# Second layer norm's row statistics: taken window by window at the end of each graph window instead of in a separate pass

A Trainium2 kernel in raw Bass, reviewed for correctness before it was run.

## The reference

~~~python
import numpy as np
import jax
import jax.numpy as jnp
def _softmax(x, axis=-1):
    return jax.nn.softmax(x, axis=axis)
def _gelu(x):
    return jax.nn.gelu(x, approximate=True)
def _silu(x):
    return jax.nn.silu(x)
def _sigmoid(x):
    return jax.nn.sigmoid(x)
def _layernorm(x, axis=-1, eps=1e-05):
    m = jnp.mean(x, axis=axis, keepdims=True)
    v = jnp.var(x, axis=axis, keepdims=True)
    return (x - m) / jnp.sqrt(v + eps)
def _scatter_add(tgt, idx, src, axis=0):
    return tgt.at[idx].add(src)
def _segment_sum(src, seg, n):
    return jax.ops.segment_sum(src, seg, n)
kernel_name = 'mk_gps_d1_gnn_r8_d37a01'
def setup_inputs(seed: int=0):
    np.random.seed(seed)
    _w = jnp.asarray
    def _rec_inputs():
        import jax
        import jax.numpy as jnp
        _gk = jax.random.key(seed)
        x = -0.0003713 + 1 * jax.random.normal(jax.random.fold_in(_gk, 1), (6250, 256), jnp.float32)
        src = jax.random.randint(jax.random.fold_in(_gk, 2), (100000,), 0, 6250, jnp.int32)
        dst = jnp.minimum((6250 * jax.random.uniform(jax.random.fold_in(_gk, 3), (100000,)) ** 2.0).astype(jnp.int32), 49999)
        _o = jnp.argsort(dst, stable=True)
        src = src[_o]
        dst = dst[_o]
        return (x, src, dst)
    x, src, dst = _rec_inputs()
    def _L0_gnn_setup():
        import jax, jax.numpy as jnp
        import numpy as np
        N = 6250
        E = 200000
        F_IN = 256
        F_OUT = 256
        ALPHA = 0.2
        key = jax.random.key(seed)
        ks = jax.random.split(key, 7)
        x = jax.random.normal(ks[0], (N, F_IN), dtype=jnp.float32)
        row = jax.random.randint(ks[1], (E,), 0, N, dtype=jnp.int32)
        col = jax.random.randint(ks[2], (E,), 0, N, dtype=jnp.int32)
        W_w = jax.random.normal(ks[3], (F_IN, F_OUT), dtype=jnp.float32) / np.sqrt(F_IN).astype(np.float32)
        W_b = jax.random.normal(ks[4], (F_OUT,), dtype=jnp.float32) * 0.01
        a_w = jax.random.normal(ks[5], (2 * F_OUT,), dtype=jnp.float32) / np.sqrt(2 * F_OUT).astype(np.float32)
        a_b = jax.random.normal(ks[6], (1,), dtype=jnp.float32) * 0.01
        return {'x': x, 'W_w': W_w, 'W_b': W_b, 'a_w': a_w, 'a_b': a_b, 'row': row, 'col': col}
    _L0_gnn_all = _L0_gnn_setup()
    _L0_gnn_in = {k: v for k, v in _L0_gnn_all.items() if k in ('W_w', 'W_b', 'a_w', 'a_b')}
    del _L0_gnn_all
    def _L0_mix_setup():
        import jax, jax.numpy as jnp
        import numpy as np
        NUM_HEADS = 8
        key = jax.random.key(seed)
        ks = jax.random.split(key, 5)
        B, N, C = (8, 2048, 256)
        x = jax.random.normal(ks[0], (B, N, C), dtype=jnp.float32)
        Wq = jax.random.normal(ks[1], (C, C), dtype=jnp.float32) * 0.02
        Wkv = jax.random.normal(ks[2], (2 * C, C), dtype=jnp.float32) * 0.02
        Wproj = jax.random.normal(ks[3], (C, C), dtype=jnp.float32) * 0.02
        bproj = jnp.zeros((C,), dtype=jnp.float32)
        return {'x': x, 'Wq': Wq, 'Wkv': Wkv, 'Wproj': Wproj, 'bproj': bproj}
    _L0_mix_all = _L0_mix_setup()
    _L0_mix_in = {k: v for k, v in _L0_mix_all.items() if k in ('Wq', 'Wkv', 'Wproj', 'bproj')}
    del _L0_mix_all
    def _L0_ffn_setup():
        import jax, jax.numpy as jnp
        import numpy as np
        NUM_EXPERTS = 8
        TOP_K = 2
        B, S, D = (8, 1024, 256)
        def _moe(tokens, router_w, w1, b1, w2, b2):
            N = tokens.shape[0]
            E = router_w.shape[0]
            logits = tokens.astype(jnp.float32) @ router_w.astype(jnp.float32).T
            probs = jax.nn.softmax(logits, axis=-1)
            rw, re = jax.lax.top_k(probs, TOP_K)
            if TOP_K > 1:
                rw = rw / jnp.maximum(rw.sum(-1, keepdims=True), 1e-12)
            rw = rw.astype(tokens.dtype)
            combine = jnp.zeros((N, E), tokens.dtype).at[jnp.arange(N)[:, None], re].set(rw)
            out = tokens
            for e in range(E):
                h = jax.nn.gelu(tokens @ w1[e] + b1[e], approximate=False)
                y = h @ w2[e] + b2[e]
                out = out + combine[:, e:e + 1] * y
            return out
        key = jax.random.key(seed)
        ks = jax.random.split(key, 4)
        scale = 1.0 / np.sqrt(D).astype(np.float32)
        return {'input_embeddings': jax.random.normal(ks[0], (B, S, D), jnp.float32), 'router_w': jax.random.normal(ks[1], (NUM_EXPERTS, D), jnp.float32) * scale, 'w1': jax.random.normal(ks[2], (NUM_EXPERTS, D, D), jnp.float32) * scale, 'b1': jnp.zeros((NUM_EXPERTS, D), jnp.float32), 'w2': jax.random.normal(ks[3], (NUM_EXPERTS, D, D), jnp.float32) * scale, 'b2': jnp.zeros((NUM_EXPERTS, D), jnp.float32)}
    _L0_ffn_all = _L0_ffn_setup()
    _L0_ffn_in = {k: v for k, v in _L0_ffn_all.items() if k in ('router_w', 'w1', 'b1', 'w2', 'b2')}
    del _L0_ffn_all
    return {'x': x, 'src': src, 'dst': dst, 'L0_gnn_W_w': _L0_gnn_in['W_w'], 'L0_gnn_W_b': _L0_gnn_in['W_b'], 'L0_gnn_a_w': _L0_gnn_in['a_w'], 'L0_gnn_a_b': _L0_gnn_in['a_b'], 'L0_mix_Wq': _L0_mix_in['Wq'], 'L0_mix_Wkv': _L0_mix_in['Wkv'], 'L0_mix_Wproj': _L0_mix_in['Wproj'], 'L0_mix_bproj': _L0_mix_in['bproj'], 'L0_ffn_router_w': _L0_ffn_in['router_w'], 'L0_ffn_w1': _L0_ffn_in['w1'], 'L0_ffn_b1': _L0_ffn_in['b1'], 'L0_ffn_w2': _L0_ffn_in['w2'], 'L0_ffn_b2': _L0_ffn_in['b2']}
def reference(x, src, dst, L0_gnn_W_w, L0_gnn_W_b, L0_gnn_a_w, L0_gnn_a_b, L0_mix_Wq, L0_mix_Wkv, L0_mix_Wproj, L0_mix_bproj, L0_ffn_router_w, L0_ffn_w1, L0_ffn_b1, L0_ffn_w2, L0_ffn_b2):
    import jax
    import jax.numpy as jnp
    def _L0_gnn_ref(x, W_w, W_b, a_w, a_b, row, col):
        import jax, jax.numpy as jnp
        import numpy as np
        N = 6250
        E = 200000
        F_IN = 256
        F_OUT = 256
        ALPHA = 0.2
        Wh = x @ W_w + W_b
        f_dst_part = Wh @ a_w[:F_OUT]
        f_row_part = Wh @ a_w[F_OUT:]
        e = f_dst_part[col] + f_row_part[row] + a_b[0]
        e = jnp.where(e > 0, e, ALPHA * e)
        m = jax.ops.segment_max(e, row, num_segments=N)
        ex = jnp.exp(e - m[row])
        denom = jax.ops.segment_sum(ex, row, num_segments=N)
        att = ex / denom[row]
        h_prime = jax.ops.segment_sum(att[:, None] * Wh[col], row, num_segments=N)
        return jax.nn.relu(h_prime)
    def _L0_mix_ref(x, Wq, Wkv, Wproj, bproj):
        import jax, jax.numpy as jnp
        import numpy as np
        NUM_HEADS = 8
        B, N, C = x.shape
        h = NUM_HEADS
        d = C // h
        q = jnp.einsum('bnc,oc->bno', x, Wq).reshape(B, N, h, d).transpose(0, 2, 1, 3)
        kv = jnp.einsum('bnc,oc->bno', x, Wkv).reshape(B, N, 2, h, d)
        k = kv[:, :, 0].transpose(0, 2, 1, 3)
        v = kv[:, :, 1].transpose(0, 2, 1, 3)
        q = jax.nn.elu(q) + 1.0
        k = jax.nn.elu(k) + 1.0
        k_sum = k.sum(axis=2)
        D_inv = 1.0 / jnp.maximum(jnp.einsum('bhnd,bhd->bhn', q, k_sum), 1e-06)
        context = jnp.einsum('bhnd,bhne->bhde', k, v)
        attn = jnp.einsum('bhnd,bhde->bhne', q, context) * D_inv[..., None]
        out = attn.transpose(0, 2, 1, 3).reshape(B, N, C)
        out = jnp.einsum('bnc,oc->bno', out, Wproj) + bproj
        return out
    def _L0_ffn_ref(input_embeddings, router_w, w1, b1, w2, b2):
        import jax, jax.numpy as jnp
        import numpy as np
        NUM_EXPERTS = 8
        TOP_K = 2
        B, S, D = (8, 1024, 256)
        def _moe(tokens, router_w, w1, b1, w2, b2):
            N = tokens.shape[0]
            E = router_w.shape[0]
            logits = tokens.astype(jnp.float32) @ router_w.astype(jnp.float32).T
            probs = jax.nn.softmax(logits, axis=-1)
            rw, re = jax.lax.top_k(probs, TOP_K)
            if TOP_K > 1:
                rw = rw / jnp.maximum(rw.sum(-1, keepdims=True), 1e-12)
            rw = rw.astype(tokens.dtype)
            combine = jnp.zeros((N, E), tokens.dtype).at[jnp.arange(N)[:, None], re].set(rw)
            out = tokens
            for e in range(E):
                h = jax.nn.gelu(tokens @ w1[e] + b1[e], approximate=False)
                y = h @ w2[e] + b2[e]
                out = out + combine[:, e:e + 1] * y
            return out
        b, s, d = input_embeddings.shape
        tokens = input_embeddings.reshape(b * s, d)
        return _moe(tokens, router_w, w1, b1, w2, b2).reshape(b, s, d)
    xn = _layernorm(x, axis=-1)
    x = x + _L0_gnn_ref(xn, L0_gnn_W_w, L0_gnn_W_b, L0_gnn_a_w, L0_gnn_a_b, src, dst) + _L0_mix_ref(xn[None], L0_mix_Wq, L0_mix_Wkv, L0_mix_Wproj, L0_mix_bproj)[0]
    x = x + _L0_ffn_ref(_layernorm(x, axis=-1)[None], L0_ffn_router_w, L0_ffn_w1, L0_ffn_b1, L0_ffn_w2, L0_ffn_b2)[0]
    return x
_drawn_inputs = setup_inputs
def setup_inputs(seed=0):
    import zlib
    import numpy as np
    out = dict(_drawn_inputs(seed))
    spreads = {'L0_mix_bproj': (0.0, 0.1), 'L0_ffn_b1': (0.0, 0.327), 'L0_ffn_b2': (0.0, 0.1)}
    factors = {'L0_gnn_W_b': 3.9, 'L0_mix_Wq': 8.0, 'L0_mix_Wkv': 8.0, 'L0_mix_Wproj': 8.0}
    for name, (base, spread) in spreads.items():
        noise = np.random.default_rng([zlib.crc32(name.encode()), seed]).standard_normal(out[name].shape)
        drawn = base * np.exp(spread * noise) if base else spread * noise
        out[name] = jnp.asarray(drawn.astype(out[name].dtype))
    for name, factor in factors.items():
        out[name] = (out[name] * factor).astype(out[name].dtype)
    return out
~~~

## The kernel before

This version passed the check below.

Parts that the change does not touch are left out, as marked.

~~~python
from contextlib import ExitStack
import concourse.bass as bass
from concourse import mybir
F32 = mybir.dt.float32
I32 = mybir.dt.int32
U16 = mybir.dt.uint16
BF16 = mybir.dt.bfloat16
F16 = mybir.dt.float16
ALU = mybir.AluOpType
ACT = mybir.ActivationFunctionType
AX = mybir.AxisListType
P = 128
ds = bass.ds
def graph_layer(nc, x, src, dst, W_w, W_b, a_w, a_b, Wq, Wkv, Wproj, bproj, router_w, w1, b1, w2, b2, out):
    N, D = x.shape
    E = src.shape[0]
    X = router_w.shape[0]
    H = 8
    DH = D // H
    ALPHA = 0.2
    W = -(-N // P)
    LAST = N - (W - 1) * P
    EC = -(-E // P)
    EFULL = E // EC
    EREST = E - EFULL * EC
    assert EFULL == P - 1 and EREST > 0
    FROM = P - 32
    GT = 4
    GE = GT * P
    GR = 6
    NG = (E + (GE - 1) * W + W - 1) // GE
    NGL = (NG - GR) // GR
    T = NG * GT
    TP = T + -(-EC // P)
    SC = 64
    SH = SC // 2
    FIRST = 2 * SC
    U7 = max(u for u in range(1, 8) if W % u == 0)
    TW = D + 2
    MG = NG
    NB = 4
    FULL = (W - 1) // NB
    REST = W - FULL * NB
    NB = 4
    FULL = (W - 1) // NB
    REST = W - FULL * NB
    SV = 2
    table = nc.dram_tensor("table", [W * P, TW], F32).ap()
    binned = nc.dram_tensor("binned", [P * TP, 2], I32).ap()
    with ExitStack() as ctx:
        def sb(name, shape, dt=F32):
            return ctx.enter_context(nc.sbuf_tensor(name, shape, dt))
        def sem(name):
            return ctx.enter_context(nc.semaphore(name))
        xs = sb("xs", [P, W, D])
        work = sb("work", [P, W * TW])
        tab = work[:, :].rearrange("p (w c) -> p w c", w=W)
# ... lines 58 to 72 left out
        WE = X * 2 * D
# ... lines 74 to 96 left out
        wqT = sb("wqT", [P, 2, D])
        wpT = sb("wpT", [P, 2, D])
        wbb = sb("wbb", [P, D])
        adst = sb("adst", [P, D])
        asrc = sb("asrc", [P, D])
        abb = sb("abb", [P, 1])
        bpb = sb("bpb", [P, D])
        ident = sb("ident", [P, P])
        onesf = sb("onesf", [P, P])
        before = sb("before", [P, P])
        iotap = sb("iotap", [P, P])
        iotab = sb("iotab", [P, P], F16)
        valid = sb("valid", [P, W])
        epsc = sb("epsc", [P, 1])
        srci = part(EC).bitcast(I32)
        dsti = part(EC).bitcast(I32)
        rank = part(2, EC)
        posf = part(EC)
        winb = part(EC // 2).bitcast(BF16)
        maskb = part(2, EC // 2).bitcast(BF16)
        onebf = part(EC // 2).bitcast(BF16)
        slot = sb("slot", [P, EC], I32)
        lst = sb("lst", [P, TP, 2], I32)
        rec = lst[:, 0:EC, :]
        lst_f = lst[:, :, :].rearrange("p t c -> p (t c)").bitcast(F32)
        cnt = sb("cnt", [P, W])
        ntf = sb("ntf", [P, W])
        nti = sb("nti", [P, W], I32)
        tend = sb("tend", [P, W])
        tendi = sb("tendi", [P, W + 1], I32)
        base = sb("base", [P, W])
        ntc = sb("ntc", [64, 1])
        ntci = sb("ntci", [64, 1], I32)
        tec = sb("tec", [64, 1])
        tsc = sb("tsc", [64, 1])
        sidx = sb("sidx", [P, 2, SH], I32)
        srec = sb("srec", [P, 2, SH, 2], I32)
        stats7 = sb("stats7", [P, U7, 6])
        agg7 = sb("agg7", [P, U7, 2])
        idle = sb("idle", [P, 1])
        rest = sb("rest", [P, 1])
        carry = sb("carry", [P, 1])
        mv = sb("mv", [P, W, 2])
        sd = sb("sd", [P, W])
        rs = sb("rs", [P, W])
        xn = sb("xn", [P, D])
        wh = sb("wh", [P, D])
        prod = sb("prod", [P, 2, D])
        xnT = sb("xnT", [P, 2, P])
        frc = sb("frc", [P, W])
        ek = sb("ek", [P, D])
        rk = sb("rk", [P, D])
        kk = sb("kk", [P, D])
        vv = sb("vv", [P, D + 1])
        eq = sb("eq", [P, D])
        rq = sb("rq", [P, D])
        cmax = sb("cmax", [P, 1])
        c1 = sb("c1", [1, 1])
        coff = sb("coff", [P, 1])
        frT = sb("frT", [64, P])
        inw = sb("inw", [64, MG])
        startw = sb("startw", [64, MG])
        stw = sb("stw", [64, MG])
        meta = sb("meta", [P, MG, GT + 3])
        bd = sb("bd", [P, 2, D + H])
        dinv = sb("dinv", [P, H])
        dmx = sb("dmx", [P, H])
        gidx = sb("gidx", [P, GR, GT], I32)
        place[0] = 0
        G = part(GR, GT, TW)
        Gh = work[:, 0:GR * GT * TW].bitcast(F16).rearrange("p (r j c) -> p r j c", r=GR, j=GT)
        hot = part(GR, GT, P // 2).bitcast(F16)
        V = part(2, GT, P)
        OT = part(2, GT, P)
        Sp = [part(2, GT, P // 2).bitcast(F16) for _ in range(2)]
# ... lines 172 to 175 left out
        U = part(D + 1)
# ... lines 177 to 194 left out
        rd = sb("rd", [P, 1])
        x2 = (xn[:, :], wh[:, :])
        x2T = [xnT[:, :, :]] + [prod[:, n, :].rearrange("p (h c) -> p h c", h=2) for n in range(2)]
        norms = (0, 2, 3)
        lg, ex, sc, one1, one2 = (lst_f[:, n * W * X:(n + 1) * W * X].rearrange("p (w e) -> p w e", e=X)
                                  for n in range(5))
        comb = slot[:, 0:W * X].bitcast(F32).rearrange("p (w e) -> p w e", e=X)
        from_end = sb("from_end", [P, X])
        started = sb("started", [P, 6])
        none = sb("none", [P, 5])
        top, key, tot, rt = cnt, ntf, tend, base
        bank = [ctx.enter_context(nc.psum_tensor(f"bank{n}", [P, 512], F32)) for n in range(8)]
        loaded = {n: sem("loaded_" + n) for n in ("edges", "neighbours", "x", "raw", "weights", "experts", "list")}
        filled, padded = sem("filled"), sem("padded")
        consts = sem("consts")
        masks = sem("masks")
        blank = sem("blank")
        dv = sem("dv")
        counted, r_mask, r_scan, r_set = sem("counted"), sem("r_mask"), sem("r_scan"), sem("r_set")
        prefix, ntc_done, slot_done = sem("prefix"), sem("ntc_done"), sem("slot_done")
        staged = [sem(f"staged{i}") for i in range(2)]
        scattered = [sem(f"scattered{i}") for i in range(2)]
        wt_ps, wt_sb = sem("wt_ps"), sem("wt_sb")
        stat1, stat2, stat3, std_done, rstd_done = sem("stat1"), sem("stat2"), sem("stat3"), sem("std_done"), sem("rstd_done")
        n_xn, n_xt, n_xnT, n_wh, n_kv, n_q, n_tab, n_tab2, n_fd, n_hi, n_lo, n_kraw, n_kk, n_qraw, n_qT, n_ctx = (
            sem("n_" + k) for k in ("xn", "xt", "xnT", "wh", "kv", "q", "tab", "tab2", "fd", "hi", "lo", "kraw", "kk", "qraw", "qT",
                                    "ctx"))
        ctx_zero = sem("ctx_zero")
        table_out = sem("table_out")
        c_in, c_ps = sem("c_in"), sem("c_ps")
        tiles_in, meta_ps, meta_sb = sem("tiles_in"), sem("meta_ps"), sem("meta_sb")
        bd_done = sem("bd_done")
        a_qs, a_num, a_dm, a_di, a_att, a_at, a_attT, a_pj, a_mix, a_x = (
            sem("a_" + k) for k in ("qs", "num", "dm", "di", "att", "at", "attT", "pj", "mix", "x"))
        listed, carried = sem("listed"), sem("carried")
        rows_in = [sem(f"rows_in{i}") for i in range(GR)]
        (e_m4, e_fdp, e_hot, e_V, e_VT, e_ml, e_mx, e_cc, e_R, e_gc, e_gg, e_OT, e_EX, e_s1, e_s2,
         e_s3, e_s4, e_w4, e_w4l, e_Sl, e_S, e_A, e_U) = (sem("e_" + k) for k in (
             "m4", "fdp", "hot", "V", "VT", "ml", "mx", "cc", "R", "gc", "gg", "OT", "EX", "s1", "s2",
             "s3", "s4", "w4", "w4l", "Sl", "S", "A", "U"))
        f_dn, f_rd, f_hh, f_x = (sem("f_" + k) for k in ("dn", "rd", "hh", "x"))
        w_hi, w_lo, b_parts = sem("w_hi"), sem("w_lo"), sem("b_parts")
        m_st, m_ag0, m_ag, m_sd, m_rs, m_x2, m_x1, m_xt, m_xhi, m_xlo, m_lg, m_diff, m_ex, m_comb = (
            sem("m_" + k) for k in ("st", "ag0", "ag", "sd", "rs", "x2", "x1", "xt", "xhi", "xlo", "lg", "diff", "ex",
                                    "comb"))
        m_up, m_gelu, m_hi, m_lo, m_y, m_acc, m_out = (
            sem("m_" + k) for k in ("up", "gelu", "hi", "lo", "y", "acc", "out"))
        binned_p = binned.rearrange("(p t) c -> p t c", t=TP)
        assert MG <= 512
        turned, spreads, sums = (0, 6), (1, 7), (2, 3)
        def row(a, n):
            return a.rearrange("(a n) -> a n", a=1).to_broadcast([n, a.shape[0]])
        block = ctx.enter_context(nc.Block())
        @block.sync
        def _(sp):
            a = FROM
            for n, (arr, buf) in enumerate(((src, srci), (dst, dsti))):
                edges = loaded["edges" if n == 0 else "neighbours"]
                sp.dma_start(buf[0:a, :], arr[0:a * EC].rearrange("(p c) -> p c", c=EC)).then_inc(edges, 16)
                sp.wait_ge(padded, 2)
                sp.dma_start(buf[a:EFULL, :], arr[a * EC:EFULL * EC].rearrange("(p c) -> p c", c=EC)
                             ).then_inc(edges, 16)
                sp.dma_start(buf[EFULL:EFULL + 1, 0:EREST], arr[EFULL * EC:E].rearrange("(p c) -> p c", p=1)
                             ).then_inc(edges, 16)
            sp.wait_ge(filled, 1)
            sp.dma_start(xs[:, 0:W - 1, :], x[0:(W - 1) * P, :].rearrange("(w p) c -> p w c", p=P)
                         ).then_inc(loaded["x"], 16)
            sp.dma_start(xs[0:LAST, W - 1, :], x[(W - 1) * P:N, :]).then_inc(loaded["x"], 16)
            sp.wait_ge(filled, 3)
            sp.dma_start(binned_p, lst[:, :, :]).then_inc(blank, 16)
            sp.dma_start(wraw[:, 0:2, :], Wq.rearrange("(h p) c -> p h c", p=P)).then_inc(loaded["raw"], 16)
            sp.dma_start(wraw[:, 2:6, :], Wkv.rearrange("(h p) c -> p h c", p=P)).then_inc(loaded["raw"], 16)
            sp.dma_start(wraw[:, 6:8, :], Wproj.rearrange("(h p) c -> p h c", p=P)).then_inc(loaded["raw"], 16)
            sp.dma_start(rws, router_w).then_inc(loaded["raw"], 16)
            sp.dma_start(b1r, b1).then_inc(loaded["raw"], 16)
            sp.dma_start(wws[:, :, :], W_w.rearrange("(h p) c -> p h c", p=P)).then_inc(loaded["weights"], 16)
            sp.dma_start(wbb[:, :], row(W_b, P)).then_inc(loaded["weights"], 16)
            sp.dma_start(adst[:, :], row(a_w[0:D], P)).then_inc(loaded["weights"], 16)
            sp.dma_start(asrc[:, :], row(a_w[D:2 * D], P)).then_inc(loaded["weights"], 16)
            sp.dma_start(abb[:, :], row(a_b, P)).then_inc(loaded["weights"], 16)
            sp.dma_start(bpb[:, :], row(bproj, P)).then_inc(loaded["weights"], 16)
# ... lines 276 to 292 left out
            def result(i, n):
                rows = ds(i * (NB * P), n * P)
                sp.dma_start(out[rows, :].rearrange("(w p) c -> p w c", p=P), xs[:, ds(i * NB, n), :]
                             ).then_inc(m_out, 16)
            with sp.Fori(0, FULL) as i:
                sp.wait_ge(m_acc, i * (NB * X) + (NB * X + NB))
                result(i, NB)
            sp.wait_ge(m_acc, FULL * NB * X + REST * X + NB)
            if REST > 1:
                result(FULL, REST - 1)
            sp.dma_start(out[(W - 1) * P:N, :], xs[0:LAST, W - 1, :]).then_inc(m_out, 16)
            sp.wait_ge(m_out, 16 * (FULL + min(REST, 2)))
        @block.gpsimd
        def _(pool):
            pool.memset(xs[:, W - 1, :], 0.0).then_inc(filled, 1)
            pool.memset(lst[:, :, 0], 0).then_inc(filled, 1)
            pool.memset(lst[:, :, 1], -1).then_inc(filled, 1)
# ... lines 310 to 348 left out
            for i0, i1 in ((1, FIRST // SC), (FIRST // SC, full)):
                with pool.Fori(i0, i1) as i:
                    for b in range(2):
                        pool.wait_ge(scattered[b], i * (16 * SH))
# ... lines 353 to 376 left out
            for r in range(GR):
                gather(r, r)
            with pool.Fori(1, NGL) as i:
                for r in range(GR):
                    pool.wait_ge(e_A, i * GR + (r + 1 - GR))
# ... lines 382 to 386 left out
        def _(act):
# ... lines 388 to 396 left out
            act.wait_ge(stat2, W // U7)
            act.activation(sd[:, :], mv[:, :, 1], ACT.Sqrt, bias=epsc[:, :]).then_inc(std_done, 1)
            def turned_norm(i):
                act.wait_ge(n_xt, i + 1)
# ... lines 401 to 415 left out
            turned_norm(0)
            with act.Fori(0, W - 1) as i:
                node(i)
            node(W - 1, False)
# ... lines 420 to 433 left out
            queries(0, False)
            with act.Fori(0, W - 1) as i:
                queries(i + 1)
                attended(i)
# ... lines 438 to 473 left out
                ins.then_inc(e_S, 1)
            def change(g):
                r = g[1] % GR
                act.wait_ge(e_gc, g[0] + 1)
                act.activation(gg[:, r:r + 1], gc[:, r:r + 1], ACT.Exp, bias=m4[:, r, GT + 1:GT + 2]
                               ).then_inc(e_gg, 1)
            def neighbours(r, c):
                act.copy(gidx[:, r, :], lst[:, c, 0]).then_inc(listed, 1)
            def step(g, r, k, first=False, left=NG):
                if left > 3:
                    values((g + 3, r + 3), k)
                if left > 2:
                    one_hot_turned((g + 2, r + 2))
                if not (first and r < -1) and left > 1:
                    exps((g + 1, r + 1))
                if left > 2:
                    change((g + 2, r + 2))
                if not (first and r < 0):
                    if left > GR:
                        neighbours(r, slice((g + GR) * GT, (g + GR + 1) * GT) if first or left < NG else
                                   ds(g * GT + GR * GT, GT))
                    if left > 4:
                        group_data(g + 4, (r + 4) % GR, slice(g + 4, g + 5) if first or left < NG else ds(g + 4, 1))
                if not (first and r < -1) and left > 1:
                    weights((g + 1, r + 1), not (first and r < 1))
            for r in range(GR):
                neighbours(r, slice(r * GT, (r + 1) * GT))
            for g in range(4):
                group_data(g, g, slice(g, g + 1))
            values((0, 0), 16 * GT)
            for r in range(-2, GR):
                step(r, r, 16 * GT * (1 + (r + 3) // GR), True)
            with act.Fori(1, NGL) as i:
                for r in range(GR):
                    step(i * GR + r, r, i * (16 * GT) + 16 * GT * (1 + (r + 3) // GR))
            for g in range(NGL * GR, NG):
                step(g, g % GR, 16 * GT * (1 + (g + 3) // GR), left=NG - g)
            act.wait_ge(m_ag, W // U7)
            act.activation(sd[:, :], mv[:, :, 1], ACT.Sqrt, bias=epsc[:, :]).then_inc(m_sd, 1)
            with act.Fori(0, W // U7) as i:
                for u in range(U7):
                    w = i * U7 + u
                    act.wait_ge(m_xt, w + 2)
                    if u == 0 or u > 2:
                        act.wait_ge(m_xlo, w + (-1 if u else 1))
                        act.wait_ge(m_lg, w + (-1 if u else 1))
                    x2t = bank[norms[u % 3]][:, 0:D].rearrange("p (h c) -> p h c", h=2)
                    act.copy(x2p[0][:, :, ds(w * P, P)], x2t)
                    act.copy(x2T[u % 3], x2t).then_inc(m_xhi, 1)
            act.wait_ge(m_diff, 1)
            act.activation(ex, lg, ACT.Exp).then_inc(m_ex, 1)
            act.wait_ge(b_parts, 1)
            def hidden(k, b, e, n):
                act.wait_ge(m_up, k + 1)
                act.wait_ge(m_lo, k + 1)
                for f in range(2):
                    act.activation(hT[:, f, 0:n * P], bank[4 + 2 * b + f][:, 0:n * P], ACT.Gelu,
                                   bias=b1c[:, f, e:e + 1]).then_inc(m_gelu, 1)
                act.wait_ge(m_gelu, k * 2 + 6)
                act.copy(hTp[0][:, b, :, 0:n * P], hT[:, :, 0:n * P]).then_inc(m_hi, 1)
            with act.Fori(0, FULL) as i:
                for e in range(X):
                    act.wait_ge(m_y, i * (NB * X) + (NB * e + NB))
                    hidden(i * X + e, e % 2, e, NB)
            for e in range(X):
                act.wait_ge(m_y, 2 * NB + FULL * NB * X + (REST * (e - 1) if e else -NB))
                hidden(FULL * X + e, e % 2, e, REST)
        @block.tensor
        def _(pe):
            pe.wait_ge(consts, 12)
            pe.wait_ge(loaded["raw"], 16 * 5)
            for n in range(8):
                for h in range(2):
                    mm = pe.transpose(bank[n][:, h * P:(h + 1) * P], wraw[:, n, h * P:(h + 1) * P], ident[:, :])
                mm.then_inc(wt_ps, 1)
# ... lines 549 to 589 left out
            turn_norm(0)
            with pe.Fori(0, W - 1) as i:
                node(i)
            node(W - 1, False)
# ... lines 594 to 620 left out
            project(0)
            with pe.Fori(1, W - 1) as i:
                pe.wait_ge(a_mix, i)
                project(i)
# ... lines 625 to 664 left out
            for r in range(-2, GR):
                step(r, r, True)
            with pe.Fori(1, NGL) as i:
                for r in range(GR):
                    step(i * GR + r, r)
            for g in range(NGL * GR, NG):
                step(g, g % GR, left=NG - g)
            with pe.Fori(0, W // U7) as i:
                for u in range(U7 + 1):
                    w = i * U7 + u
                    if u < U7:
                        pe.wait_ge(m_x2, w + 1)
                        pe.wait_ge(m_xhi, w + (-1 if u > 2 else 1))
                        for h in range(2):
                            mm = pe.transpose(bank[norms[u % 3]][:, h * P:(h + 1) * P],
                                              x2[u % 2][:, h * P:(h + 1) * P], ident[:, :])
                        mm.then_inc(m_xt, 1)
                    if u:
                        pe.wait_ge(m_xhi, w + 1)
                        for h in range(2):
                            mm = pe.matmul(bank[1][:, ds((w - 1) * X, X)], x2T[(u - 1) % 3][:, h, :], rwT[:, h, :],
                                           start=(h == 0), stop=(h == 1))
                        mm.then_inc(m_lg, 1)
            PAIRS = ((0, 0), (0, 1), (1, 0))
            def up(k, b, e, i, n):
# ... lines 690 to 714 left out
            pe.wait_ge(b_parts, 1)
            pe.wait_ge(m_xlo, W + 1)
            up(0, 0, 0, 0, NB)
            with pe.Fori(0, FULL - 1) as i:
                batch(i, NB, NB)
            batch(FULL - 1, NB, REST)
            batch(FULL, REST, 0)
        @block.vector
        def _(dve):
            steps = [0]
            def link(ins):
                steps[0] += 1
                ins.then_inc(dv, 1)
                dve.wait_ge(dv, steps[0])
            def pause():
                dve.memset(idle[:, :], 0.0)
            dve.memset(srci[FROM:P, EREST:EC], (W + 1) * P).then_inc(padded, 1)
# ... lines 732 to 735 left out
            link(dve.tensor_copy(winb, slot[:, :]))
            with dve.Fori(0, W // U7) as i:
                for u in range(U7):
                    if u > 1:
# ... lines 740 to 762 left out
            for q, (from_, to) in enumerate(((0, FIRST), (FIRST, EC))):
                cols = slice(from_, to)
                def mask(w, b):
                    dve.tensor_scalar(maskb[:, b, cols], winb[:, cols], iotap[:, ds(w, 1)], None, ALU.is_equal
                                      ).then_inc(r_mask, 1)
                with dve.Fori(0, W // U7) as i:
                    dve.wait_ge(r_set, i * U7 + (q * W + 1))
                    mask(i * U7, 0)
                    for u in range(U7):
# ... lines 772 to 778 left out
                        dve.wait_ge(r_scan, w + (q * W + 1))
                        pause()
                        dve.tensor_copy(base[:, ds(w, 1)], rank[:, b, to - 1:to])
                        dve.copy_predicated(posf[:, cols], maskb[:, b, cols].bitcast(U16), rank[:, b, cols]
# ... lines 783 to 797 left out
            dve.wait_ge(loaded["x"], 32)
            with dve.Fori(0, W // U7) as i:
                for u in range(U7):
                    dve.bn_stats(stats7[:, u, :], xs[:, ds(i * U7 + u, 1), :].rearrange("p a c -> p (a c)")
                                 ).then_inc(stat1, 1)
                dve.wait_ge(stat1, i * U7 + U7)
                pause()
                for u in range(U7):
                    dve.bn_aggr(agg7[:, u, :], stats7[:, u, :]).then_inc(stat3, 1)
                dve.wait_ge(stat3, i * U7 + U7)
                pause()
                dve.tensor_copy(mv[:, ds(i * U7, U7), :], agg7[:, :, :]).then_inc(stat2, 1)
                dve.wait_ge(stat2, i + 1)
            dve.wait_ge(std_done, 1)
            dve.reciprocal(rs[:, :], sd[:, :]).then_inc(rstd_done, 1)
            dve.wait_ge(rstd_done, 1)
            link(dve.memset(tabh[:, :, D:D + 1], 1.0))
            link(dve.memset(tabh[:, :, D + 1:D + 2], 0.0))
            dve.wait_ge(loaded["weights"], 16 * 6)
            def normed(i):
                dve.tensor_scalar(xn[:, :], xs[:, ds(i, 1), :].rearrange("p a c -> p (a c)"), mv[:, ds(i, 1), 0],
                                  rs[:, ds(i, 1)], ALU.subtract, ALU.mult).then_inc(n_xn, 1)
            def node(i, more=True):
                dve.wait_ge(n_wh, i + 1)
# ... lines 822 to 844 left out
            normed(0)
            with dve.Fori(0, W - 1) as i:
                node(i)
            node(W - 1, False)
# ... lines 849 to 874 left out
            def add_projection(i):
                x_i = xs[:, ds(i, 1), :].rearrange("p a c -> p (a c)")
                dve.wait_ge(a_pj, i + 1)
                dve.tensor_tensor(mixs, bank[7][:, 0:D], bpb[:, :], ALU.add).then_inc(a_mix, 1)
# ... lines 879 to 881 left out
            attention(0)
            with dve.Fori(0, W - 1) as i:
                attention(i + 1)
                add_projection(i)
# ... lines 886 to 905 left out
                ins = dve.tensor_scalar(hot[:, r, j, :], iotab[:, :], m4[:, r, j:j + 1], None, ALU.is_equal)
                if j == GT - 1:
                    ins.then_inc(e_hot, 1)
            def largest(g, r):
                dve.wait_ge(e_VT, g + 1)
                dve.tensor_reduce(mloc[:, r:r + 1], bank[turned[r % 2]][:, :], AX.X, ALU.max).then_inc(e_ml, 1)
            def running(g, r):
                dve.wait_ge(e_ml, g + 1)
                dve.scalar_tensor_tensor(mx[:, r:r + 1], mx[:, (r - 1) % GR:(r - 1) % GR + 1],
                                         m4[:, r, GT:GT + 1], mloc[:, r:r + 1], ALU.mult, ALU.max
                                         ).then_inc(e_mx, 1)
            def top_score(g, r):
                dve.wait_ge(e_mx, g + 1)
                dve.scalar_tensor_tensor(cc[:, r:r + 1], mx[:, r:r + 1], coff[:, :], pr[:, r, 0:1],
                                         ALU.subtract, ALU.add).then_inc(e_cc, 1)
            def shift(g, r):
                dve.wait_ge(e_cc, g + 1)
                dve.scalar_tensor_tensor(pr[:, r, 1:2], cc[:, r:r + 1], ALPHA, cc[:, r:r + 1], ALU.mult, ALU.max
                                         ).then_inc(e_R, 1)
            def shift_change(g, r):
                dve.wait_ge(e_R, g + 1)
                dve.tensor_scalar(gc[:, r:r + 1], pr[:, (r - 1) % GR, 1:2], pr[:, r, 1:2], 0.0, ALU.subtract, ALU.min
                                  ).then_inc(e_gc, 1)
            def window_end(g):
                with dve.If(dve.snap(last_group) == g + 1):
                    w = dve.snap(window, min_val=0, max_val=W - 1)
                    dve.wait_ge(e_U, g + 1)
                    dve.tensor_scalar(dn[:, :], U[:, D:D + 1], 1e-30, None, ALU.max).then_inc(f_dn, 1)
                    dve.wait_ge(f_dn, w + 1)
                    dve.reciprocal(rd[:, :], dn[:, :]).then_inc(f_rd, 1)
                    dve.wait_ge(f_rd, w + 1)
                    dve.tensor_scalar(hh, U[:, 0:D], rd[:, :], 0.0, ALU.mult, ALU.max).then_inc(f_hh, 1)
                    dve.wait_ge(f_hh, w + 1)
                    x_w = xs[:, ds(w, 1), :].rearrange("p a c -> p (a c)")
                    dve.tensor_tensor(x_w, x_w, hh, ALU.add).then_inc(f_x, 1)
                    dve.wait_ge(f_x, w + 1)
                    pause()
                    dve.reg_load(last_group, tendi[0:1, ds(w + 1, 1)])
                    dve.reg_add(window, window, 1)
            def add_up(g, r, first=False):
                if not first:
                    dve.wait_ge(e_U, g)
                dve.wait_ge(e_gg, g + 1)
                dve.wait_ge(e_A, g + 1)
                dve.scalar_tensor_tensor(U, U, gg[:, r:r + 1], bank[2 + r % 2][:, 0:D + 1], ALU.mult, ALU.add
                                         ).then_inc(e_U, 1)
            def spread_of(r):
                return bank[spreads[r % 2]][:, 0:2 * GT].rearrange("p (j c) -> p j c", c=2)
            def edge_sum(g, r):
                dve.wait_ge(e_EX, g + 1)
                dve.tensor_tensor(s1[:, r, :], spread_of(r)[:, :, 0], G[:, r, :, D + 1], ALU.add).then_inc(e_s1, 1)
            def edge_score(g, r):
                dve.wait_ge(e_s1, g + 1)
                dve.scalar_tensor_tensor(s2[:, r, :], s1[:, r, :], ALPHA, s1[:, r, :], ALU.mult, ALU.max
                                         ).then_inc(e_s2, 1)
            def less_shift(g, r):
                dve.wait_ge(e_s2, g + 1)
                dve.tensor_tensor(s3[:, r, :], s2[:, r, :], spread_of(r)[:, :, 1], ALU.subtract).then_inc(e_s3, 1)
            def bounded(g, r):
                dve.wait_ge(e_s3, g + 1)
                dve.tensor_scalar(s4[:, r, :], s3[:, r, :], 0.0, None, ALU.min).then_inc(e_s4, 1)
            def second_part(g, r):
                dve.wait_ge(e_w4, g + 1)
                dve.tensor_tensor(w4l[:, r, :], w4[:, r, :], w4h[:, r, :], ALU.subtract).then_inc(e_w4l, 1)
            def weights(g, r, freed):
                dve.wait_ge(e_w4l, g + 1)
                if freed:
                    dve.wait_ge(e_A, g - 1)
                for j in range(GT):
                    ins = dve.tensor_scalar(Sp[1][:, r % 2, j, :], hot[:, r, j, :], w4l[:, r, j:j + 1], None,
                                            ALU.mult)
                ins.then_inc(e_Sl, 1)
            def step(g, r, first=False, left=NG):
                n, nr, s, sr, o, orr = g + 1, (r + 1) % GR, g + 2, (r + 2) % GR, g + 3, (r + 3) % GR
                scored = not (first and r < -1) and left > 1
                shifted = left > 2
                added = not (first and r < 1)
                if left > 3:
                    dve.wait_ge(e_m4, o + 1)
                    if not (first and r < 3):
                        dve.wait_ge(e_S, o - 5)
                        dve.wait_ge(e_Sl, o - 5)
                    for j in range(GT):
                        one_hot(o, orr, j)
                shift_steps = [largest, running, top_score, shift, shift_change] if shifted else []
                score_steps = [edge_sum, edge_score, less_shift, bounded] if scored else []
                for m in range(5):
                    if m < len(shift_steps):
                        shift_steps[m](s, sr)
                    if m < len(score_steps):
                        score_steps[m](n, nr)
                if added:
                    add_up(g - 1, (r - 1) % GR, first and r == 1)
                if scored:
                    second_part(n, nr)
                    weights(n, nr, added)
                if added:
                    window_end(g - 1)
            dve.wait_ge(e_m4, 1)
            for j in range(GT):
                one_hot(0, 0, j)
            for r in range(-2, GR):
                step(r, r, True)
            with dve.Fori(1, NGL) as i:
                for r in range(GR):
                    step(i * GR + r, r)
            for g in range(NGL * GR, NG):
                step(g, g % GR, left=NG - g)
            add_up(NG - 1, (NG - 1) % GR)
            window_end(NG - 1)
            with dve.Fori(0, W // U7) as i:
                for u in range(U7):
                    dve.bn_stats(stats7[:, u, :], xs[:, ds(i * U7 + u, 1), :].rearrange("p a c -> p (a c)")
                                 ).then_inc(m_st, 1)
                dve.wait_ge(m_st, i * U7 + U7)
                pause()
                for u in range(U7):
                    dve.bn_aggr(agg7[:, u, :], stats7[:, u, :]).then_inc(m_ag0, 1)
                dve.wait_ge(m_ag0, i * U7 + U7)
                pause()
                dve.tensor_copy(mv[:, ds(i * U7, U7), :], agg7[:, :, :]).then_inc(m_ag, 1)
                dve.wait_ge(m_ag, i + 1)
            dve.wait_ge(m_sd, 1)
            dve.reciprocal(rs[:, :], sd[:, :]).then_inc(m_rs, 1)
            dve.wait_ge(m_rs, 1)
            def norm(w, u):
                x_i = xs[:, ds(w, 1), :].rearrange("p a c -> p (a c)")
                dve.wait_ge(m_xt, w + (0 if u > 1 else 1))
                dve.wait_ge(m_x1, w + (0 if u > 1 else 1))
                dve.tensor_scalar(x2[u % 2], x_i, mv[:, ds(w, 1), 0], rs[:, ds(w, 1)], ALU.subtract, ALU.mult
                                  ).then_inc(m_x2, 1)
            def norm_lo(w, u):
                cols = ds(w * P, P)
                dve.wait_ge(m_xhi, w + 2)
                dve.tensor_tensor(x2p[1][:, :, cols], x2T[u % 3], x2p[0][:, :, cols], ALU.subtract
                                  ).then_inc(m_xlo, 1)
            def norm_add(w, u):
                x_i = xs[:, ds(w, 1), :].rearrange("p a c -> p (a c)")
                dve.wait_ge(m_x2, w + 1)
                dve.tensor_tensor(x_i, x_i, x2[u % 2], ALU.add).then_inc(m_x1, 1)
            for n, m in enumerate((m_xt, m_x1, m_xlo, m_lg, m_xhi)):
                dve.memset(none[:, n:n + 1], 0.0).then_inc(m, 1)
            with dve.Fori(0, W // U7) as i:
                for u in range(U7 + 2):
                    w = i * U7 + u
                    if u < U7:
                        norm(w, u)
                    if u > 1:
                        norm_lo(w - 2, u - 2)
                    if u < U7:
                        norm_add(w, u)
            dve.memset(started[:, 1:2], 0.0).then_inc(m_lo, 1)
            dve.memset(started[:, 2:3], 0.0).then_inc(m_gelu, 4)
            dve.memset(started[:, 3:4], 0.0).then_inc(m_y, 2 * NB)
            dve.memset(started[:, 4:5], 0.0).then_inc(m_acc, NB)
            def wide(a):
                return a[:, :].rearrange("p (w a) -> p w a", a=1).to_broadcast([P, W, X])
            keys = from_end[:, :].rearrange("p (a e) -> p a e", a=1).to_broadcast([P, W, X])
            dve.wait_ge(m_lg, W + 1)
            link(dve.tensor_copy(lg, bank[1][:, 0:W * X].rearrange("p (w e) -> p w e", e=X)))
            link(dve.tensor_reduce(top[:, :], lg, AX.X, ALU.max))
            dve.tensor_tensor(lg, lg, wide(top), ALU.subtract).then_inc(m_diff, 1)
            dve.wait_ge(m_diff, 1)
            def largest_of(v, one, value):
                link(dve.tensor_tensor(one, v, value, ALU.is_equal))
# ... lines 1071 to 1073 left out
            link(dve.memset(top[:, :], 0.0))
            largest_of(lg, one1, wide(top))
            link(dve.scalar_tensor_tensor(sc, one1, -3e38, lg, ALU.mult, ALU.add))
            link(dve.tensor_reduce(top[:, :], sc, AX.X, ALU.max))
            largest_of(sc, one2, wide(top))
# ... lines 1079 to 1083 left out
            split(0, 0, NB)
            dve.wait_ge(m_ex, 1)
            link(dve.tensor_reduce(tot[:, :], ex, AX.X, ALU.add))
            link(dve.reciprocal(rt[:, :], tot[:, :]))
            link(dve.tensor_tensor(ex, ex, wide(rt), ALU.mult))
            link(dve.tensor_tensor(sc, ex, one1, ALU.mult))
            link(dve.tensor_reduce(tot[:, :], sc, AX.X, ALU.add))
            link(dve.tensor_scalar(tot[:, :], tot[:, :], 1e-12, None, ALU.max))
            link(dve.reciprocal(rt[:, :], tot[:, :]))
            link(dve.tensor_tensor(comb, sc, wide(rt), ALU.mult))
            def add(y, i, e, n):
                for j in range(n):
                    dve.wait_ge(m_y, y + (2 * NB + j + 1))
                    dve.wait_ge(m_acc, y + (NB - (n if e else NB) + j + 1))
                    x_w = xs[:, ds(i * NB + j, 1), :].rearrange("p a c -> p (a c)")
                    dve.scalar_tensor_tensor(x_w, bank[j][:, 0:D], comb[:, ds(i * NB + j, 1), e], x_w,
                                             ALU.mult, ALU.add).then_inc(m_acc, 1)
            def batch(i, n, after):
                for e in range(X):
# ... lines 1103 to 1106 left out
                    add(i * (NB * X) + n * e, i, e, n)
            dve.wait_ge(m_x1, W + 1)
            with dve.Fori(0, FULL - 1) as i:
                batch(i, NB, NB)
            batch(FULL - 1, NB, REST)
            batch(FULL, REST, 0)
_INS = ['x', 'src', 'dst', 'L0_gnn_W_w', 'L0_gnn_W_b', 'L0_gnn_a_w', 'L0_gnn_a_b', 'L0_mix_Wq', 'L0_mix_Wkv',
        'L0_mix_Wproj', 'L0_mix_bproj', 'L0_ffn_router_w', 'L0_ffn_w1', 'L0_ffn_b1', 'L0_ffn_w2', 'L0_ffn_b2']
def kernel(**inputs):
    import numpy as _np
    import concourse.bacc as _bacc
    from concourse import mybir as _mybir
    from concourse.bass_utils import run_bass_kernel_spmd as _run
    nc = _bacc.Bacc("TRN2", target_bir_lowering=False, num_devices=1)
    arrays, args = {}, []
    for name in _INS:
        a = _np.ascontiguousarray(inputs[name])
        arrays[f"in_{name}_dram"] = a
        args.append(nc.dram_tensor(f"in_{name}_dram", a.shape, _mybir.dt.from_np(a.dtype), kind="ExternalInput").ap())
    shape = inputs['x'].shape
    args.append(nc.dram_tensor("out_dram", shape, _mybir.dt.float32, kind="ExternalOutput").ap())
# ... lines 1128 to 1130 left out
~~~

## The change

The second layer norm needs a mean and variance for every row of `xs` after the attention and graph terms are added. The old version made a separate pass over all 49 windows once the edge phase was over. This version runs `bn_stats` on each window as soon as `window_end` has added its graph result, and keeps the six statistics per window in a new buffer `wstats`. After the edge phase only 49 short `bn_aggr` instructions remain, writing straight into `mv`, so the Vector engine has less to do before the MoE part can start.

~~~diff
--- before.py
+++ after.py
@@ -130,8 +130,9 @@
         tec = sb("tec", [64, 1])
         tsc = sb("tsc", [64, 1])
         sidx = sb("sidx", [P, 2, SH], I32)
         srec = sb("srec", [P, 2, SH, 2], I32)
+        wstats = sb("wstats", [P, W, 6])
         stats7 = sb("stats7", [P, U7, 6])
         agg7 = sb("agg7", [P, U7, 2])
         idle = sb("idle", [P, 1])
         rest = sb("rest", [P, 1])
@@ -233,10 +234,10 @@
              "m4", "fdp", "hot", "V", "VT", "ml", "mx", "cc", "R", "gc", "gg", "OT", "EX", "s1", "s2",
              "s3", "s4", "w4", "w4l", "Sl", "S", "A", "U"))
         f_dn, f_rd, f_hh, f_x = (sem("f_" + k) for k in ("dn", "rd", "hh", "x"))
         w_hi, w_lo, b_parts = sem("w_hi"), sem("w_lo"), sem("b_parts")
-        m_st, m_ag0, m_ag, m_sd, m_rs, m_x2, m_x1, m_xt, m_xhi, m_xlo, m_lg, m_diff, m_ex, m_comb = (
-            sem("m_" + k) for k in ("st", "ag0", "ag", "sd", "rs", "x2", "x1", "xt", "xhi", "xlo", "lg", "diff", "ex",
+        m_st, m_ag, m_sd, m_rs, m_x2, m_x1, m_xt, m_xhi, m_xlo, m_lg, m_diff, m_ex, m_comb = (
+            sem("m_" + k) for k in ("st", "ag", "sd", "rs", "x2", "x1", "xt", "xhi", "xlo", "lg", "diff", "ex",
                                     "comb"))
         m_up, m_gelu, m_hi, m_lo, m_y, m_acc, m_out = (
             sem("m_" + k) for k in ("up", "gelu", "hi", "lo", "y", "acc", "out"))
         binned_p = binned.rearrange("(p t) c -> p t c", t=TP)
@@ -507,9 +508,9 @@
                 for r in range(GR):
                     step(i * GR + r, r, i * (16 * GT) + 16 * GT * (1 + (r + 3) // GR))
             for g in range(NGL * GR, NG):
                 step(g, g % GR, 16 * GT * (1 + (g + 3) // GR), left=NG - g)
-            act.wait_ge(m_ag, W // U7)
+            act.wait_ge(m_ag, W)
             act.activation(sd[:, :], mv[:, :, 1], ACT.Sqrt, bias=epsc[:, :]).then_inc(m_sd, 1)
             with act.Fori(0, W // U7) as i:
                 for u in range(U7):
                     w = i * U7 + u
@@ -939,8 +940,10 @@
                     x_w = xs[:, ds(w, 1), :].rearrange("p a c -> p (a c)")
                     dve.tensor_tensor(x_w, x_w, hh, ALU.add).then_inc(f_x, 1)
                     dve.wait_ge(f_x, w + 1)
                     pause()
+                    dve.bn_stats(wstats[:, ds(w, 1), :].rearrange("p a c -> p (a c)"), x_w).then_inc(m_st, 1)
+                    pause()
                     dve.reg_load(last_group, tendi[0:1, ds(w + 1, 1)])
                     dve.reg_add(window, window, 1)
             def add_up(g, r, first=False):
                 if not first:
@@ -1012,20 +1015,11 @@
             for g in range(NGL * GR, NG):
                 step(g, g % GR, left=NG - g)
             add_up(NG - 1, (NG - 1) % GR)
             window_end(NG - 1)
-            with dve.Fori(0, W // U7) as i:
-                for u in range(U7):
-                    dve.bn_stats(stats7[:, u, :], xs[:, ds(i * U7 + u, 1), :].rearrange("p a c -> p (a c)")
-                                 ).then_inc(m_st, 1)
-                dve.wait_ge(m_st, i * U7 + U7)
-                pause()
-                for u in range(U7):
-                    dve.bn_aggr(agg7[:, u, :], stats7[:, u, :]).then_inc(m_ag0, 1)
-                dve.wait_ge(m_ag0, i * U7 + U7)
-                pause()
-                dve.tensor_copy(mv[:, ds(i * U7, U7), :], agg7[:, :, :]).then_inc(m_ag, 1)
-                dve.wait_ge(m_ag, i + 1)
+            dve.wait_ge(m_st, W)
+            for w in range(W):
+                dve.bn_aggr(mv[:, w, :], wstats[:, w, :]).then_inc(m_ag, 1)
             dve.wait_ge(m_sd, 1)
             dve.reciprocal(rs[:, :], sd[:, :]).then_inc(m_rs, 1)
             dve.wait_ge(m_rs, 1)
             def norm(w, u):
~~~

## The check

The check is the build for the chip, then a run in the instruction-level simulator with its race detector on. The run must end, and the outputs must be finite and agree with the reference within bounds. The ways it can end:

A. it passes
B. a data race: two accesses to the same memory (SBUF, PSUM or DRAM) that nothing orders, a PSUM bank conflict among them
C. a semaphore race: a wait that different increments can meet, or an increment or clear that is not ordered with a wait and can change what the wait sees
D. deadlock or hang: instructions wait on each other for ever, whether the build finds the cycle, the simulator stops, or the run times out
E. NaN or inf turns up in an output or on the way
F. wrong values: finite, but they differ from the reference by more than the check allows
G. a read of memory that was never written or still holds another tile's data, or an access out of bounds
H. the build refuses the kernel: no space, an operand or instruction that the hardware rules do not allow, or a check of the builder such as low-precision accumulation
I. the chip stops the program with an error

## The review, before the run

Sizes: N = 6250 and D = 256 give W = 49, LAST = 106 and U7 = 7. E = 100000 and GE = 512 give NG = 244.

**Is `x_w` final when it is measured?** `xs` receives the attention term in the loop of `attention` and `add_projection`, before the edge phase in Vector program order. The graph term is added by `dve.tensor_tensor(x_w, x_w, hh, ALU.add).then_inc(f_x, 1)`. `dve.wait_ge(f_x, w + 1)` stands between that add and the new `bn_stats`, so the same-engine read after write has its semaphore. The next visible writer of `xs` is `norm_add`, which runs after `wait_ge(m_st, W)`. Safe.

**Count of `m_st`.** There is one increment per `window_end` that fires, and one wait for 49. The body fires when `last_group == g + 1`, then loads the next window's end. Segments are by `src` (passed as `row`), drawn uniformly, so a full window has about 2048 edges and the last about 1700. None is empty. The old version needed all 49 firings too, or some rows would lack the graph term. After window 48, `tendi` has a 50th column to load, as before. The wait for the full total cannot be met by a subset of increments. No hang and no semaphore ambiguity.

**Count of `m_ag`.** There are 49 `bn_aggr` increments, and the Scalar wait is changed from `W // U7` to `W`. With 7 left there, Sqrt would have started early; it was changed. `m_sd` then orders the Vector reads of `mv` and `rs` in `norm` behind the aggregation.

**`mv` reuse.** Its earlier readers are the first Sqrt, ordered by `std_done`, and `normed`, which finished many semaphore waits earlier. The old code rewrote `mv` at the same point.

**`wstats`.** Each window writes its own six columns, and all 49 are written before any is read. The shapes are [P,6] from [P,256], then [P,2] from [P,6], the same as `stats7` and `agg7` had. A size-1 dynamic slice with the same rearrange is already used on `xs`. No uninitialised read.

**Names.** `m_ag0` loses its definition and its visible uses. `stats7` and `agg7` stay for the first norm.

**Numerics.** The same instructions run on the same values. The 22 unused rows of window 48 were also measured before and stay finite.

**`bn_aggr` straight after a wait.** The old code put `pause()` between them, but there the wait value came from a loop register. Here the value is the constant 49. Constant waits directly before Vector instructions are common here through `link`.

**SBUF space.** `wstats` adds 49 × 6 × 4 = 1176 bytes per partition. The file reuses buffers hard (`top, key, tot, rt = cnt, ntf, tend, base`). `xs` and `work` alone take about 98 KiB, and the expert weights are out of sight. The Trainium skill's SBUF page gives roughly 208 KiB usable on trn2. The total cannot be closed from the visible lines, but a one-kilobyte overflow would need an almost full partition.

**Least trusted place.** `pause()` is `dve.memset(idle[:, :], 0.0)`. `window_end` now runs `pause()`, `bn_stats`, `pause()` with no wait between the two memsets of the same bytes. Elsewhere in the visible code, two pauses have an increment and a wait between them. The author also gives successive memsets separate columns in `none` and `started`, and waits on own-engine write-after-read hazards (`e_Sl`, `m_x1`). A detector that treats same-engine write-after-write as unordered would report `idle`. On the engine, both writes store the same zero, one queue issues them in order, and nothing reads `idle`. The hazard that the skill's VectorE page measures on one engine is read after write. This is the main residual risk, but more likely tolerated than reported.

Chances: A 0.56, B 0.22, C 0.02, D 0.04, E 0.01, F 0.03, G 0.02, H 0.09, I 0.01.

Forecast: A

## The result

The version failed with a data race.

~~~text
RaceCondition: Single-core race (core 0)
WRITE(idle) without proper synchronization with prior op WRITE(idle) which is DVE instruction #1560, but this WRITE is only synchronized with DVE instructions through #1559.
Prior Instruction I-5349 : DVE Memset wait:S[f_x]>=R[DVE_tmp_5334] out=[dt.float32@idle_set:[[1, 128], [1, 1]]] mode=Const constant=0 
Current Instruction I-5357 : DVE Memset out=[dt.float32@idle_set:[[1, 128], [1, 1]]] mode=Const constant=0 
~~~

## The repair

A later version passed the same check. Against the failing version:

~~~diff
--- before.py
+++ after.py
@@ -936,18 +936,19 @@
                     dve.reciprocal(rd[:, :], dn[:, :]).then_inc(f_rd, 1)
                     dve.wait_ge(f_rd, w + 1)
                     dve.tensor_scalar(hh, U[:, 0:D], rd[:, :], 0.0, ALU.mult, ALU.max).then_inc(f_hh, 1)
                     dve.wait_ge(f_hh, w + 1)
                     x_w = xs[:, ds(w, 1), :].rearrange("p a c -> p (a c)")
                     dve.tensor_tensor(x_w, x_w, hh, ALU.add).then_inc(f_x, 1)
                     dve.wait_ge(f_x, w + 1)
                     pause()
                     dve.bn_stats(wstats[:, ds(w, 1), :].rearrange("p a c -> p (a c)"), x_w).then_inc(m_st, 1)
+                    dve.wait_ge(m_st, w + 1)
                     pause()
                     dve.reg_load(last_group, tendi[0:1, ds(w + 1, 1)])
                     dve.reg_add(window, window, 1)
             def add_up(g, r, first=False):
                 if not first:
                     dve.wait_ge(e_U, g)
                 dve.wait_ge(e_gg, g + 1)
                 dve.wait_ge(e_A, g + 1)
                 dve.scalar_tensor_tensor(U, U, gg[:, r:r + 1], bank[2 + r % 2][:, 0:D + 1], ALU.mult, ALU.add
~~~

## Why

**The fault.** `pause()` is `dve.memset(idle[:, :], 0.0)`, and every call writes the same buffer. The change leaves `window_end` with this sequence on the Vector engine:

- `dve.tensor_tensor(x_w, x_w, hh, ALU.add).then_inc(f_x, 1)`
- `dve.wait_ge(f_x, w + 1)`
- `pause()`
- `dve.bn_stats(...).then_inc(m_st, 1)`
- `pause()`

The wait on `f_x` proves that the add is complete, and with it everything earlier in the queue. The first memset comes after that add, so this wait says nothing about it. The memset carries no increment of its own. `bn_stats` behind it does increment `m_st`, but nothing waits on `m_st` before the second memset.

**How the message follows.** The prior instruction, I-5349, is a Memset with `wait:S[f_x]>=R[DVE_tmp_5334]`, which identifies it as the first `pause()`. It is Vector instruction #1560. The detector holds the engine synchronized only through #1559. The add stands directly before the first `pause()` among the Vector instructions and is what the `f_x` wait covers, so #1559 fits it.

The current instruction, I-5357, is a Memset with no wait at all, which is the second `pause()`. It writes the same 128 × 1 float32 elements of `idle`. Two Vector writes of the same bytes with no wait or explicit drain between them that covers the first are reported, although both are on one engine.

The version before had one `pause()` in `window_end`. Between its calls in successive windows lay the waits on `f_dn`, `f_rd`, `f_hh` and `f_x`, so each memset was covered before the next.

**The repair.** Its one added line, `dve.wait_ge(m_st, w + 1)`, stands between `bn_stats` and the second `pause()`. Each firing of `window_end` raises `m_st` once. The register `window` goes up by one per firing, so the `bn_stats` of window w brings `m_st` to exactly w + 1. The wait therefore requires this window's `bn_stats` to finish. That instruction is issued behind the first memset, so the detector now counts both as complete.

This is a real ordering, not a change that hides the access. It protects bytes whose value does not matter, so the computed result is not what it rescues. Because the repaired version passed with only this line added, the counts of `m_st` and `m_ag`, the space for `wstats`, the direct `bn_aggr` into `mv` and the numerics are not at fault. The changed Scalar wait `act.wait_ge(m_ag, W)` and the removal of `m_ag0` have nothing to do with the race.

**Not settled.** The message does not say at which window the report came. Removing the second `pause()`, or giving it its own column, would also take away this pair of writes. Neither was run, and the first would change which instruction stands between `bn_stats` and `reg_load`.

## On a chip

Harm on a chip is unlikely: both memsets store 0.0 to the same bytes, and no visible line reads `idle`. The Trainium skill's page on DVE operands and state describes the engine's queue as one in-order queue, and the same-engine stale-data hazard measured on its VectorE page is read after write. No chip run is shown, so this rests on the code and those pages.

## The review in hindsight

The review found the exact cause and place but forecast A. It wrote that `window_end` runs `pause()`, `bn_stats`, `pause()` "with no wait between the two memsets of the same bytes", and then closed with "more likely tolerated than reported".

The step that went wrong was to decide by harm on the engine: same zero, one queue, no reader. The check runs a race detector, so the question was whether the detector demands a semaphore between two accesses of one engine.

The code gave evidence on that, partly in places the review itself listed. `none` and `started` give each successive memset its own column. `step` waits on the Vector engine's own `e_Sl` before `one_hot` overwrites `hot`, and `norm` waits on its own `m_x1` before it overwrites `x2`. In the removed loop, the two `pause()` calls had `then_inc(m_ag0, 1)` and `dve.wait_ge(m_ag0, i * U7 + U7)` between them. A kernel that passed with such care at each of these repeats is evidence that the ordering is required, and the new pair lacked it.

The counts of `m_st` and `m_ag`, the `wstats` lifetimes and the numerics were judged rightly, as the repaired version's pass shows.

## What to carry to other kernels

When an instruction is inserted among hand-synchronized ones, list every buffer written twice, scratch included, and name the wait that covers the first write before the second. A wait on an earlier instruction's semaphore does not cover a memset issued after it, and an increment that nothing waits on orders nothing. This race detector reported two writes of one engine to the same bytes even though both stored the same constant, so harmless contents are no reason to expect a pass.
